# A change to a kernel

A Trainium2 kernel in raw Bass. Each change is traced through the code before it is run; then its result is given, and at the end why.

## The inputs

From the reference program:

~~~python
kernel_name = 'mk_flamingo_gated_d4_seqx_r8_f17b95'
~~~

The reference program's inputs, by name, type and shape:

~~~text
x: float32 [16, 64, 128]
ctx_1024: float32 [16, 64, 128]
mask_BxS_ff1: float32 [16, 64]
mask_BxS2_ik0: int32 [16, 64]
g_xattn: float32 [4]
g_ffn: float32 [4]
L0_ffn_gate_w: float32 [8, 128]
L0_ffn_gate_b: float32 [8]
L0_ffn_w1: float32 [8, 128, 512]
L0_ffn_b1: float32 [8, 512]
L0_ffn_w2: float32 [8, 512, 128]
L0_ffn_b2: float32 [8, 128]
L1_xattn_wq: float32 [128, 128]
L1_xattn_bq: float32 [128]
L1_xattn_wk: float32 [128, 128]
L1_xattn_bk: float32 [128]
L1_xattn_wv: float32 [128, 128]
L1_xattn_bv: float32 [128]
L1_xattn_wo: float32 [128, 128]
L1_xattn_bo: float32 [128]
L1_ffn_Wg: float32 [8, 128]
L1_ffn_W1: float32 [8, 352, 128]
L1_ffn_W2: float32 [8, 128, 352]
L1_ffn_W3: float32 [8, 352, 128]
L2_xattn_Ws: float32 [128, 128]
L2_xattn_W: float32 [128, 128]
L2_xattn_w: float32 [128, 1]
L2_xattn_b: float32 [1, 128]
L2_xattn_Wcw: float32 [1, 128]
L2_xattn_bcw: float32 [1]
L2_xattn_Wcb: float32 [1, 128]
L2_xattn_bcb: float32 [1]
L2_ffn_Wg: float32 [16, 128]
L2_ffn_W1: float32 [16, 128, 128]
L2_ffn_b1: float32 [16, 128]
L2_ffn_W2: float32 [16, 128, 128]
L2_ffn_b2: float32 [16, 128]
L2_ffn_W3: float32 [16, 128, 128]
L2_ffn_b3: float32 [16, 128]
L3_xattn_W_q: float32 [128, 128]
L3_xattn_W_k: float32 [128, 128]
L3_xattn_W_v: float32 [128, 128]
L3_xattn_W_o: float32 [128, 128]
L3_ffn_shared_up: float32 [1, 128, 512]
L3_ffn_shared_down: float32 [1, 512, 128]
L3_ffn_routed_up: float32 [8, 128, 512]
L3_ffn_routed_down: float32 [8, 512, 128]
L3_ffn_router_w: float32 [128, 8]
~~~

## The kernel

This version passes the check below. Parts that the changes do not touch are left out, as marked.

~~~python
# ... lines 1 to 3 stand in the diff
from concourse import mybir
F32 = mybir.dt.float32
F32R = mybir.dt.float32r
BF16 = mybir.dt.bfloat16
I32 = mybir.dt.int32
ACT = mybir.ActivationFunctionType
ALU = mybir.AluOpType
AX = mybir.AxisListType.X
P = 128
B, S = 16, 64
T = B * S
TILES = T // P
HALF = T // 2
HT = TILES // 2
HEADS, HD = 16, 8
# ... lines 19 to 22 left out
class Moe:
    def __init__(self, layer, experts, hidden, gated, slots, topk, ahead, routed=None):
        self.layer, self.experts, self.gated, self.slots, self.topk, self.ahead = layer, experts, gated, slots, topk, ahead
        self.routed = routed or experts
        self.hidden = hidden
        self.chunks = [(f, min(P, hidden - f)) for f in range(0, hidden, P)]
        self.n = len(self.chunks) * (2 if gated else 1)
        self.total = self.n * experts
        self.up = hidden * (2 if gated else 1)
        self.width = self.up + P * len(self.chunks)
        self.gates = 2 if gated else 1
        self.down_total = self.total + (not gated)
# ... lines 35 to 41 stand in the diff
    "p_first": {"gates": (8,), "ident": (P,), "cen": (P,)},
    "p_attn1": {"rope": (4, S), "hmask": (4,), "rmask": (4,), "abias": (7,), "attn1": (6, P), "wg0": (8,), "gb0": (8,), "mb0": (8, 5)},
    "p_rest": {"attn3": (6, P), "wg1": (8,), "wg2": (16,), "before": (4, 4), "wg3": (8,), "l2w": (2, P), "l2pad": (63,), "l2uv": (2, 158), "l2b": (3,),
               "perm": (P,), "mb2": (16, 2), "mb2out": (P,)},
    "p_bf16": {"ident16": (P,), "warm": (4 * P,)},
}
def bcast(ap, dim, count):
    shape = list(ap.shape)
    return ap.unsqueeze(dim).broadcast_to(shape[:dim] + [count] + shape[dim:])
def flamingo(nc, a, out):
    ctx = ExitStack()
    with ctx:
        def sb(name, shape, dt=F32):
            return ctx.enter_context(nc.sbuf_tensor(name, shape, dt))
        def sem(name):
            return ctx.enter_context(nc.semaphore(name))
        x = sb("x", [P, T])
        n = sb("n", [P, T])
        n_hi = sb("n_hi", [P, T], F32R)
        n_lo = sb("n_lo", [P, T], F32R)
        xc = sb("xc", [P, T])
        sq = sb("sq", [P, T])
        diag = sb("diag", [P, T])
        ctxT = sb("ctxT", [P, T])
        kT = [sb("kT1", [P, T]), sb("kT3", [P, T])]
        vblk = [sb("vblk1", [P, B, 8, 18]), sb("vblk3", [P, B, 8, 18])]
# ... lines 68 to 74 stand in the diff
        h_act = sb("h_act", [P, 2, T])
        h_hi = sb("h_hi", [P, 2, T], F32R)
        h_lo = sb("h_lo", [P, 2, T], F32R)
        g_sb = sb("g_sb", [P, 2, T])
        y_g = sb("y_g", [P, 2, T])
        packed = {}
        for name, fields in PACKS.items():
            total = sum(int(np.prod(shape)) for shape in fields.values())
            tile = sb(name, [P, total], BF16 if name == "p_bf16" else F32)
            at_col = 0
            for field, shape in fields.items():
                size = int(np.prod(shape))
# ... lines 87 to 90 left out
        ident, cen_w, tg = packed["ident"], packed["cen"], packed["gates"]
# ... lines 92 to 107 left out
        gT = sb("gT", [16, T])
        g_rows = [nc.dram_tensor(f"g_rows{m.layer}", (m.routed, T), F32, kind="Internal").ap() for m in MOES]
# ... lines 110 to 113 left out
        ps = ctx.enter_context(nc.psum_tensor("ps", [P, 8, 512], F32))
# ... lines 115 to 118 left out
        qT, aoT = xc, sq
        SCB = (2, 0)
        DOTS = (6, 5)
        KBANK = ((6, 6), (0, 2))
        VBANK = (6, 0)
        sums = work[:, 0:6 * T].rearrange("p (r c) -> p r c", r=3)
        tanhs = work[:, 6 * T:12 * T].rearrange("p (r c) -> p r c", r=3)
# ... lines 126 to 131 stand in the diff
        tg_ready, zeros = sem("tg_ready"), sem("zeros")
        dve_link, pool_link = sem("dve_link"), sem("pool_link")
        x_done = [sem("x_done0"), sem("x_done1")]
        ln = {k: sem(f"ln_{k}") for k in ("mean", "xc", "sq", "var", "eps", "rstd", "diag", "bc", "n", "hi", "lo")}
        pre = {k: sem(f"pre_{k}") for k in ("kv", "scan", "proj", "k", "v", "vcp", "txt", "txtcp", "uv", "uvcp", "wo")}
# ... lines 137 to 145 stand in the diff
            return rt[name][:, 0:TILES * width].rearrange("p (c e) -> p c e", e=width)
        def linker(eng, s):
            count = [0]
            def link(ins):
                count[0] += 1
                ins.then_inc(s, 1)
                eng.wait_ge(s, count[0])
            return link
# ... lines 154 to 167 stand in the diff
        def sum_of(g):
            b, f = g // 2, (g // 2) * S + 32 * (g % 2)
            return (sums[:, g % 3].rearrange("p (f s) -> p f s", s=S), bcast(xc[:, f:f + 32], 2, S), bcast(txt[:, b * S:(b + 1) * S], 1, 32))
        block = ctx.enter_context(nc.Block())
        @block.sync
        def _(sp):
            sp.dma_start(x[:, :], a["xT"]).then_inc(in_x, 16)
            sp.dma_start(packed["p_first"][:, :], a["p_first"]).then_inc(in_pack["p_first"], 16)
            sp.dma_start(ctxT[:, :], a["ctxT"]).then_inc(in_ctx, 16)
            sp.dma_start(packed["p_attn1"][:, :], a["p_attn1"]).then_inc(in_pack["p_attn1"], 16)
            sp.dma_start(packed["p_rest"][:, :], a["p_rest"]).then_inc(in_pack["p_rest"], 16)
            def load(m, e):
                u = e % m.slots
                if e >= m.slots:
                    low_ready(sp, m, e - m.slots, "u")
                    low_ready(sp, m, e - m.slots, "d")
# ... lines 184 to 199 stand in the diff
                    sp.dma_start(qmask[:, :], a["mask_rows"]).then_inc(in_pack["mask"], 16)
                for e in range(m.slots, 2 * m.slots):
                    load(m, e)
                sp.wait_ge(once["gT"], m.layer + 1)
                sp.dma_start(g_rows[m.layer], gT[0:m.routed, :]).then_inc(once["rows"], 16)
                sp.wait_ge(once["rows"], 16 * (m.layer + 1))
                for e in range(8):
# ... lines 207 to 217 stand in the diff
            sp.wait_ge(s_out, 32)
        @block.tensor
        def _(pe):
            def keep_busy(count, bank):
                for _ in range(count):
# ... lines 223 to 227 left out
            def norm_var(j, t):
                pe.wait_ge(ln["sq"], 2 * j + t + 1)
                for i in range(HT):
                    c = t * HT + i
                    mm = pe.matmul(ps[:, 2 + t, i:i + 1], sq[:, c * P:(c + 1) * P], var_w[:, :], start=True, stop=True)
                mm.then_inc(ln["var"], 1)
            def norm_spread(j, t):
                pe.wait_ge(ln["diag"], 2 * j + t + 1)
                pe.matmul(ps[:, 4 + t], ones_w[:, :], diag[:, half(t)], start=True, stop=True).then_inc(ln["bc"], 1)
            def logits(m, t):
                E = m.routed
                pe.wait_ge(ln["n"], 2 * (2 * m.layer + 1) + t + 1)
                for c in range(t * HT, (t + 1) * HT):
                    mm = pe.matmul(ps[:, 6, c * E:(c + 1) * E], n[:, c * P:(c + 1) * P], wg[m.layer], start=True, stop=True)
                mm.then_inc(once["logit"], 1)
            def norm(j, between=None):
# ... lines 244 to 255 left out
                pe.wait_ge(ln["xc"], 2 * j + 2)
# ... lines 257 to 271 left out
            def prepare_values(i, q, part=None):
# ... lines 273 to 275 left out
                for b in range(4 * q + 2 * (part or 0), 4 * q + (2 if part == 0 else 4)):
                    for h2 in range(2):
                        mm = pe.matmul(ps[h2 * S:(h2 + 1) * S, VBANK[i] + q % 2, (b % 4) * P:(b % 4 + 1) * P],
# ... lines 279 to 284 left out
            def prepare_weighted(r, part):
                for b in range(B // 2 * part, B // 2 * (part + 1)):
                    mm = pe.matmul(ps[:, 7, r * S:(r + 1) * S], l2uvpad[:, r, 30 - 2 * b:30 - 2 * b + P], ctxT[:, b * S:(b + 1) * S],
# ... lines 288 to 290 left out
            def attention(i):
# ... lines 292 to 302 left out
                def scores(p):
# ... lines 304 to 309 left out
                    for r in range(4):
                        cols = slice(256 * (r % 2), 256 * (r % 2) + 256)
                        for b in range(2):
                            c = p * P + b * S
                            mm = pe.matmul(ps[b * S:(b + 1) * S, SCB[p % 2] + r // 2, cols], q_rows[:, r, c:c + S],
                                           kexp[:, 2 * p + b], start=True, stop=True)
                    mm.then_inc(at["sc"], 1)
                def turn(p):
# ... lines 318 to 321 left out
                    for hp in range(8):
                        if hp % 4 == 0 and g:
                            pe.wait_ge(at["trcp"], 2 * g - 1 + hp // 4)
                        mm = pe.transpose(ps[:, 4 + hp // 4, (hp % 4) * P:(hp % 4 + 1) * P],
# ... lines 326 to 328 left out
                def values(p):
# ... lines 330 to 332 left out
                    for hp in range(8):
                        if hp % 4 == 0:
                            pe.wait_ge(at["trcp"], 2 * g + 1 + hp // 4)
                        for b in range(2):
                            mm = pe.matmul(ps[b * S:(b + 1) * S, 6, hp * 18:(hp + 1) * 18],
# ... lines 338 to 373 left out
            def pair_sums():
# ... lines 375 to 378 left out
                for g in range(2 * B):
# ... lines 380 to 392 left out
                    for q in range(4):
                        mm = pe.matmul(ps[32 * q:32 * q + 32, DOTS[g // B]], l2pad[:, 31 - g:63 - g],
                                       tanhs[:, g % 3, q * 512:(q + 1) * 512], start=(g % B == 0), stop=(g % B == B - 1))
                    mm.then_inc(x2["dot"], 1)
# ... lines 397 to 403 left out
            def moe(m):
                s, L = mo[m.layer], m.layer
                N, E = m.n, m.routed
                def wap(w, e, lo, size, rows=P):
                    at_col = (e % m.slots) * m.width + lo
                    return w[0:rows, at_col:at_col + size]
                def products(dst, e, lo, size, rows, hi, low, first=True, last=True):
                    passes = [(w_hi, hi), (w_hi, low), (w_lo, hi)]
                    for c, (wt, mv) in enumerate(passes):
                        for i in range(len(dst)):
                            mm = pe.matmul(dst[i], wap(wt, e, lo, size, rows), mv[i],
                                           start=(first and c == 0), stop=(last and c == 2))
                    return mm
                def up(step):
                    e, k, sl = step // N, step % N, step % 2
                    if k == 0:
# ... lines 420 to 425 stand in the diff
                                      [n_hi[:, half(t)] for t in range(2)], [n_lo[:, half(t)] for t in range(2)])
                    else:
                        f, size = m.chunks[k // 2]
                        t = k % 2
                        for i in range(2):
                            mm = products([ps[0:size, 2 * sl + i]], e, i * m.hidden + f, size, P, [n_hi[:, half(t)]], [n_lo[:, half(t)]])
                    mm.then_inc(s["hid"], 1)
# ... lines 433 to 442 stand in the diff
                            pe.wait_ge(s["gate"], m.gates * (e - 2) + k + 1)
# ... lines 444 to 451 stand in the diff
                        return
                    hv = [[h[0:size, step % 2, half(t)] for t in range(2)] for h in (h_hi, h_lo)]
                    if step == m.total - 1:
                        for t in range(2):
                            products([ps[:, acc + t]], e, m.up + ci * P, P, size, [hv[0][t]], [hv[1][t]], **ends).then_inc(s["h_used"], 1)
                    else:
                        products([ps[:, acc + t] for t in range(2)], e, m.up + ci * P, P, size, hv[0], hv[1], **ends).then_inc(s["h_used"], 1)
                def turn_gates():
                    pe.wait_ge(once["w"], L + 1)
                    w = route_view("w", E)
                    for c in range(TILES):
                        mm = pe.transpose(ps[0:E, 6 + c // HT, (c % HT) * P:(c % HT + 1) * P], w[:, c], ident)
                    mm.then_inc(once["gtr"], 1)
                def out_bias():
# ... lines 466 to 471 stand in the diff
                    pe.wait_ge(ln["lo"], 2 * L + 1)
                    up(0)
                logits(m, 1)
                pe.wait_ge(ln["lo"], 2 * L + 2)
                if not m.gated:
# ... lines 477 to 492 stand in the diff
            pe.wait_ge(in_pack["p_first"], 16)
            pe.wait_ge(consts, 1)
            norm(0)
# ... lines 496 to 517 left out
        def _(act):
            def norm_square(j, t):
                act.wait_ge(ln["mean"], 2 * j + t + 1)
                act.activation(sq[:, half(t)], ps[:, t], ACT.Square).then_inc(ln["sq"], 1)
            def norm_copy(j, t):
                act.copy(xc[:, half(t)], ps[:, t]).then_inc(ln["xc"], 1)
            def norm_high(j, t):
                act.wait_ge(ln["n"], 2 * j + t + 1)
                act.copy(n_hi[:, half(t)], n[:, half(t)]).then_inc(ln["hi"], 1)
# ... lines 527 to 534 left out
            def norm_rest(j):
                norm_square(j, 1)
                norm_copy(j, 1)
                for t in range(2):
# ... lines 539 to 544 stand in the diff
                o = u * m.width
                act.copy(w_hi[:, o:o + m.up], w_f32[:, o:o + m.up]).then_inc(s["whu"], 1)
            def split_hi_down(m, e):
                s, u = mo[m.layer], e % m.slots
                if e >= m.slots:
                    act.wait_ge(s["h_used"], m.n * (e - m.slots + 1))
                o = u * m.width
                act.copy(w_hi[:, o + m.up:o + m.width], w_f32[:, o + m.up:o + m.width]).then_inc(s["whd"], 1)
# ... lines 553 to 561 stand in the diff
                    act.copy(txt[:, half(t)], ps[:, 6 + t]).then_inc(pre["txtcp"], 1)
            def attention(i):
                base = PAIRS * i
                def out_copy(p):
# ... lines 566 to 568 left out
                    else:
                        ins = act.copy(aoT[:, p * P:(p + 1) * P], ps[:, 7, 0:P])
# ... lines 571 to 576 left out
                for p in range(PAIRS):
# ... lines 578 to 583 left out
                    for hh in range(2):
# ... lines 585 to 587 left out
                        act.copy(p_tr[:, p % 2, half(hh)], ps[:, 4 + hh]).then_inc(at["trcp"], 1)
# ... lines 589 to 600 left out
            def pair_sums():
                for g in range(2 * B):
# ... lines 603 to 609 left out
                    else:
                        act.wait_ge(x2["sumA"], g + 1 - of_pool)
                    if g >= 3:
                        act.wait_ge(x2["dot"], g - 2)
# ... lines 614 to 620 stand in the diff
                N, E = m.n, m.routed
                if L == 2:
                    act.wait_ge(once["logit"], 2 * (m.layer + 1))
                    act.activation(route_view("e", E), ps[:, 6, 0:TILES * E].rearrange("p (c e) -> p c e", e=E), ACT.Sigmoid).then_inc(once["e"], 1)
                else:
                    act.wait_ge(once["cur"], (1, 2, 0, 3)[m.layer])
                    act.activation(route_view("e", E), route_view("cur", E), ACT.Exp).then_inc(once["e"], 1)
                def hidden(step):
                    e, k, sl = step // N, step % N, step % 2
                    act.wait_ge(s["hid"], step + 1)
                    if not m.gated:
                        if step >= 2:
                            act.wait_ge(s["lo"], step - 1)
# ... lines 634 to 642 stand in the diff
                def high(step):
                    if not m.gated:
                        sl = step % 2
                        act.wait_ge(s["act"], step + 1)
                        if step >= 2:
                            act.wait_ge(s["h_used"], step - 1)
# ... lines 649 to 658 stand in the diff
                    act.copy(gT[0:E, :], ps[0:E, 6:8].rearrange("p a c -> p (a c)")).then_inc(once["gT"], 1)
                def next_weights(step, up_at, down_at):
                    for at_step, split in ((up_at, split_hi_up), (down_at, split_hi_down)):
                        e = (step - at_step) // N + m.slots
# ... lines 663 to 676 stand in the diff
                            hidden(step)
                        if step >= 1:
                            high(step - 1)
                        if step == 4:
                            copy_gates()
                        next_weights(step, N, N + 3)
                else:
                    for step in range(m.total):
                        hidden(step)
# ... lines 686 to 692 left out
            act.activation(diag[:, :], ctxT[:, :], ACT.Square).then_inc(pre["kv"], 1)
# ... lines 694 to 714 left out
        def _(dve):
# ... lines 716 to 729 left out
                dve.tensor_tensor(n_lo[:, half(t)], n[:, half(t)], n_hi[:, half(t)].bitcast(F32), ALU.subtract).then_inc(ln["lo"], 1)
# ... lines 731 to 756 left out
            def prepare_values(i, q):
# ... lines 758 to 761 left out
                for h2 in range(2):
                    rows = slice(64 * h2, 64 * h2 + 64)
                    src = ps[rows, VBANK[i] + q % 2].rearrange("p (b h c d) -> p (b h) c d", b=4, h=8, c=2)[:, :, h2]
                    dst = vblk[i][rows, 4 * q:4 * q + 4].rearrange("p b h (c d) -> p (b h) c d", c=2)[:, :, h2, 0:8]
# ... lines 766 to 833 left out
            def scale_rows(t, r):
                dve.wait_ge(x2["tw"], 2 * t + r + 1)
                rows = slice(t * P // 2, (t + 1) * P // 2)
# ... lines 837 to 845 left out
            def pair_sums():
                for t in range(2):
                    dve.wait_ge(x2["feat"], t + 1)
                    dve.tensor_scalar(xc[:, half(t)], ps[:, t], l2b[:, 0:1], None, ALU.add).then_inc(x2["fb"], 1)
                dve.wait_ge(x2["fb"], 2)
                dve.wait_ge(pre["txtcp"], 2)
                for g in range(2 * B):
# ... lines 853 to 856 left out
                    if g == 3:
                        dve.tensor_scalar(wqk3[:, 5], wqk3[:, 5], tg[:, 3:4], None, ALU.mult).then_inc(pre["wo"], 1)
# ... lines 859 to 882 left out
                for r in range(2):
                    weigh(1, r)
                norm_diag(5, 0)
                for r in range(2):
# ... lines 887 to 907 stand in the diff
                    dve.wait_ge(once["e"], m.layer + 1)
                    e4 = e.rearrange("p c (g k) -> p c g k", g=4)
                    cur4 = cur.rearrange("p c (g k) -> p c g k", g=4)
                    best, rank = rt_m[:, 2, 0:4 * TILES], rt_m[:, 3, 0:4 * TILES]
                    best, rank = (v.rearrange("p (c g) -> p c g", g=4) for v in (best, rank))
                    link(dve.tensor_reduce(best, e4, AX, ALU.max))
                    higher, same = (route_view(k, 16).rearrange("p c (g k) -> p c g k", g=4) for k in ("above", "equal"))
# ... lines 915 to 941 stand in the diff
                                  ALU.subtract).then_inc(s[f"wl{part}"], 1)
# ... lines 943 to 949 stand in the diff
                    dve.wait_ge(s["act"], step + 1)
                    b3 = moe_bias[2][:, e, 1:2] if L == 2 else 0.0
# ... lines 952 to 959 stand in the diff
                    if m.gated:
                        size = m.chunks[step % N // 2][1]
                        at_slot = (slice(0, size), (step % 4) // 2, half(step % 2))
                        src = h_part[step % parts][0:size]
                    else:
                        at_slot = (slice(0, P), step % 2)
                        src = h_act[:, step % 2]
                    dve.tensor_tensor(h_lo[at_slot], src, h_hi[at_slot].bitcast(F32), ALU.subtract).then_inc(s["lo"], 1)
                def gate(e, t=None):
                    acc, toks = acc_bank(m, e), slice(0, T) if t is None else half(t)
                    yy = ps[:, acc:acc + 2].rearrange("p a c -> p (a c)") if t is None else ps[:, acc + t]
                    dst, g = y_g[:, e % 2, toks], g_all[:, e % 8, toks]
                    dve.wait_ge(s["h_used"], N * (e + 1) if t is None else N * e + N - 1 + t)
                    dve.wait_ge(g_in[e % 8], g_loads(m, e))
                    if L == 0:
                        dve.scalar_tensor_tensor(dst, yy, moe_bias[0][:, e, 4:5], g, ALU.add, ALU.mult).then_inc(s["gate"], 1)
                    else:
                        dve.tensor_tensor(dst, yy, g, ALU.mult).then_inc(s["gate"], 1)
                def accumulate(e):
                    dve.wait_ge(s["gate"], m.gates * (e + 1))
                    if L == 3 and e == 0:
                        dve.wait_ge(s["xn"], 1)
                    if e:
                        dve.wait_ge(s["acc"], e)
                    dve.tensor_tensor(x[:, :], x[:, :], y_g[:, e % 2], ALU.add).then_inc(s["acc"], 1)
                lg = ps[:, 6, 0:TILES * E].rearrange("p (c e) -> p c e", e=E)
                cur = route_view("cur", E)
                if L == 0:
                    dve.wait_ge(once["logit"], 2 * (m.layer + 1))
                    link(dve.tensor_tensor(route_view("lg", E), lg, bcast(gb0, 1, TILES), ALU.add))
                    lg = route_view("lg", E)
                if L != 2:
                    dve.wait_ge(once["logit"], 2 * (m.layer + 1))
                    link(dve.tensor_reduce(rt_m[:, 3, 0:TILES], lg, AX, ALU.max))
                    dve.tensor_tensor(cur, lg, bcast(rt_m[:, 3, 0:TILES], 2, E), ALU.subtract).then_inc(once["cur"], 1)
                    dve.wait_ge(once["cur"], (1, 2, 0, 3)[L])
                def at_expert(step, first):
                    return (step - first) // N if step >= first and (step - first) % N == 0 else None
                def next_weights(step, up_at, down_at):
                    for at_step, part in ((up_at, "u"), (down_at, "d")):
                        e = at_expert(step, at_step)
# ... lines 1001 to 1016 stand in the diff
                    return
                if m.gated:
                    product(0)
                    route(m)
                    product(1)
                    weigh_chosen(m)
                    low(0)
                    for step in range(2, m.total + 1):
                        if step < m.total:
# ... lines 1026 to 1035 left out
                else:
                    route(m)
                    weigh_chosen(m)
                    for step in range(m.total):
                        low(step)
                        if L == 3 and step == 1:
                            dve.scalar_tensor_tensor(x[:, :], n[:, :], tg[:, 7:8], x[:, :], ALU.mult, ALU.add).then_inc(s["xn"], 1)
# ... lines 1043 to 1050 left out
                dve.wait_ge(s["acc"], e)
                for t in range(2):
                    dve.wait_ge(s["h_used"], m.down_total - 1 + t)
                    yy, xh, dst = ps[:, acc_bank(m, e) + t], x[:, half(t)], y_g[:, e % 2, half(t)]
                    if e >= E:
                        dve.scalar_tensor_tensor(xh, yy, tg[:, 4 + L:5 + L], xh, ALU.mult, ALU.add).then_inc(x_done[t], 1)
# ... lines 1057 to 1073 left out
            dve.tensor_tensor_scan(h_act[:, 1], h_act[:, 0], diag[:, :], 0.0, ALU.mult, ALU.add).then_inc(pre["scan"], 1)
# ... lines 1075 to 1083 left out
            dve.tensor_scalar(wqk1[:, 5], wqk1[:, 5], tg[:, 1:2], None, ALU.mult).then_inc(pre["wo"], 1)
# ... lines 1085 to 1101 left out
            moe(MOES[3])
        @block.gpsimd
        def _(pool):
            link = linker(pool, pool_link)
            def norm(j):
                for t in range(2):
                    r = slice(t * HT, (t + 1) * HT)
                    pool.wait_ge(ln["eps"], 2 * j + t + 1)
# ... lines 1110 to 1115 stand in the diff
                        pool.wait_ge(s[f"wh{part}"], e + 1)
                        pool.tensor_tensor(w_lo[:, o + c0:o + c1], w_f32[:, o + c0:o + c1], w_hi[:, o + c0:o + c1].bitcast(F32),
                                           ALU.subtract).then_inc(s[f"wl{part}_first"], 1)
            def expand_keys(i, q):
                src = kT[i][:, 4 * q * S:4 * (q + 1) * S].rearrange("p (b k) -> p b k", b=4)
                pool.tensor_tensor(kexp[:, 4 * q:4 * q + 4], bcast(src, 2, 4), bcast(bcast(hmask, 2, S), 1, 4), ALU.mult).then_inc(at["kexp"], 1)
# ... lines 1122 to 1158 left out
def constants():
# ... lines 1160 to 1169 left out
    scale = 1.0 / np.sqrt(HD)
# ... lines 1171 to 1173 left out
    c["before"] = np.tile(np.tril(np.ones((4, 4), np.float32), -1).reshape(1, 16), (P, 1))
# ... lines 1175 to 1181 left out
def kernel(**inputs):
# ... lines 1183 to 1186 left out
    def rows(v):
# ... lines 1188 to 1235 left out
~~~

## The check

Each version is built for the chip and then run in the instruction-level simulator with its race detector on. The run must end, and the outputs must be finite and agree with the reference within bounds. A version can fail by a data race, a semaphore race, a deadlock, NaN or inf, wrong values, a read of memory that it has not written, or a refusal by the build. The simulator fills memory that was never written with NaN and refuses most reads of bytes that still belong to an earlier tile.

## Change 1, to the kernel above

~~~diff
--- before.py
+++ after.py
@@ -1,3 +1,4 @@
+import itertools
 from contextlib import ExitStack
 import numpy as np
 import concourse.bass as bass
@@ -35,7 +36,7 @@
 MOES = [
     Moe(0, 8, 512, False, 2, 2, 2),
     Moe(1, 8, 352, True, 2, 2, 3),
-    Moe(2, 16, 128, True, 5, 4, 7),
+    Moe(2, 16, 128, True, 8, 4, 14),
     Moe(3, 9, 512, False, 2, 2, 2, routed=8),
 ]
 PACKS = {
@@ -68,7 +69,7 @@
         txt = sb("txt", [P, T])
         uv = sb("uv", [P, 2, S])
         work = sb("work", [P, 12 * T])
-        wslot = max(m.width * m.slots for m in MOES)
+        wslot = max(m.width * m.slots for m in MOES if m.layer != 2)
         w_f32 = sb("w_f32", [P, wslot])
         w_hi = sb("w_hi", [P, wslot], F32R)
         w_lo = sb("w_lo", [P, wslot], F32R)
@@ -126,6 +127,15 @@
         g_all = work[:, 4 * T:12 * T].rearrange("p (e t) -> p e t", e=8)
         h_part = [h_act[:, i // 2, (i % 2) * HALF:(i % 2 + 1) * HALF] for i in range(4)]
         h_part += [y_g[:, i // 2, (i % 2) * HALF:(i % 2 + 1) * HALF] for i in range(4)]
+        h_part += [spare[:, half_at:half_at + HALF] for spare in (txt, xc, sq, diag) for half_at in (0, HALF)]
+        STAGE, SPREAD_BY_PE = 4, 2
+        def up2_f32(e):
+            return w_f32[:, (e % STAGE) * 2 * P:(e % STAGE + 1) * 2 * P]
+        def up2(w, e):
+            return w[:, (e % 8) * 2 * P:(e % 8 + 1) * 2 * P]
+        def down2(e):
+            at_col = STAGE * 2 * P + (e % 8) * P
+            return w_f32[:, at_col:at_col + P]
         in_x, in_ctx = sem("in_x"), sem("in_ctx")
         in_pack = {name: sem(f"in_{name}") for name in (*PACKS, "mask")}
         consts = sem("consts")
@@ -137,9 +147,10 @@
         at = {k: sem(f"at_{k}") for k in ("q", "qT", "q_rows_lo", "q_rows_hi", "kexp", "sc", "max", "sub", "exp", "tr", "trcp", "pv", "ao", "aot", "aocp", "proj")}
         x2 = {k: sem(f"x2_{k}") for k in ("feat", "fb", "sumA", "sumB", "tanh", "dot", "soft", "exp", "wb", "tw", "d", "bc")}
         once = {k: sem(f"rt_{k}") for k in ("logit", "cur", "e", "w", "gtr", "gT", "rows")}
-        mo = [{k: sem(f"m{m.layer}_{k}") for k in ["hid", "act", "hi", "lo", "h_used", "whu", "whd", "wlu", "wld", "wlu_first", "wld_first"]
-              + ["mul"] * m.gated + (["scaled"] if m.layer == 2 else ["gate", "acc"]) + ["xn"] * (m.layer == 3)} for m in MOES]
-        w_in = [[sem(f"w{m.layer}_in{u}") for u in range(m.slots)] for m in MOES]
+        mo = [{k: sem(f"m{m.layer}_{k}") for k in ["hid", "act", "h_used", "whu", "wlu", "wlu_first"] + ["mul"] * m.gated
+              + (["scaled", "sel"] if m.layer == 2 else ["hi", "lo", "whd", "wld", "wld_first", "gate", "acc"]) + ["xn"] * (m.layer == 3)} for m in MOES]
+        w_in = [[sem(f"w{m.layer}_in{u}") for u in range(m.slots if m.layer != 2 else 0)] for m in MOES]
+        w2_up_in, w2_down_in = [sem(f"w2_up_in{u}") for u in range(STAGE)], [sem(f"w2_down_in{u}") for u in range(8)]
         g_in = [sem(f"g_in{e}") for e in range(8)]
         s_out = sem("s_out")
         def route_view(name, width):
@@ -154,14 +165,17 @@
         def half(t):
             return slice(t * HALF, (t + 1) * HALF)
         def g_loads(m, e):
-            before = sum(-(-(o.routed - e % 8) // 8) for o in MOES[:m.layer])
-            return 16 * (before + e // 8 + 1)
+            def by_dma(o):
+                return range(SPREAD_BY_PE if o.layer == 2 else 0, o.routed)
+            before = sum(len([x for x in by_dma(o) if x % 8 == e % 8]) for o in MOES[:m.layer])
+            return 16 * (before + len([x for x in by_dma(m) if x % 8 == e % 8 and x <= e]))
         def low_ready(eng, m, e, part):
             s = mo[m.layer]
-            if e < m.slots:
+            first = STAGE if m.layer == 2 else m.slots
+            if e < first:
                 eng.wait_ge(s[f"wl{part}_first"], e + 1)
             else:
-                eng.wait_ge(s[f"wl{part}"], e - m.slots + 1)
+                eng.wait_ge(s[f"wl{part}"], e - first + 1)
         def acc_bank(m, e):
             return 4 if m.layer == 2 else 4 + 2 * (e % 2)
         POOL_SUMS = [g for g in range(2 * B) if (g % 3 == 2 if g < 12 else g % 2 == 1)]
@@ -184,16 +198,50 @@
                 dst = w_f32[:, u * m.width:(u + 1) * m.width]
                 src = a[f"w{m.layer}"][bass.ds(e, 1)].rearrange("e p w -> (e p) w")
                 sp.dma_start(dst, src).then_inc(w_in[m.layer][u], 16)
+            def load_up2(e):
+                m = MOES[2]
+                if e >= STAGE:
+                    low_ready(sp, m, e - STAGE, "u")
+                src = a["w2"][bass.ds(e, 1), :, 0:m.up].rearrange("e p w -> (e p) w")
+                sp.dma_start(up2_f32(e), src).then_inc(w2_up_in[e % STAGE], 16)
+            def load_down2(e):
+                m = MOES[2]
+                if e >= 8:
+                    sp.wait_ge(mo[2]["h_used"], 2 * (e - 7))
+                src = a["w2"][bass.ds(e, 1), :, m.up:m.width].rearrange("e p w -> (e p) w")
+                sp.dma_start(down2(e), src).then_inc(w2_down_in[e % 8], 16)
             def spread(m, e):
-                if e >= 8:
+                if e >= 8 and not (m.layer == 2 and e < 8 + SPREAD_BY_PE):
                     sp.wait_ge(mo[m.layer]["scaled"], 2 * (e - 7))
                 sp.dma_start(g_all[:, e % 8], g_rows[m.layer][e:e + 1, :].broadcast_to([P, T])).then_inc(g_in[e % 8], 16)
             for m in MOES:
                 if m.layer:
                     last = MOES[m.layer - 1]
                     low_ready(sp, last, last.experts - 1, "u")
-                    low_ready(sp, last, last.experts - 1, "d")
+                    if m.layer != 3:
+                        low_ready(sp, last, last.experts - 1, "d")
+                if m.layer == 2:
+                    for e in range(STAGE):
+                        load_up2(e)
+                    for e in range(8):
+                        load_down2(e)
+                    for e in range(STAGE, 12):
+                        load_up2(e)
+                    sp.wait_ge(once["gT"], 3)
+                    sp.dma_start(g_rows[2], gT[0:16, :]).then_inc(once["rows"], 16)
+                    sp.wait_ge(once["rows"], 16 * 3)
+                    for e in range(SPREAD_BY_PE, 8 + SPREAD_BY_PE):
+                        spread(m, e)
+                    for e in range(12, 16):
+                        load_up2(e)
+                    for e in range(8, 16):
+                        load_down2(e)
+                        if e + SPREAD_BY_PE < 16:
+                            spread(m, e + SPREAD_BY_PE)
+                    continue
                 for e in range(m.slots):
+                    if m.layer == 3 and e == 1:
+                        sp.wait_ge(mo[2]["h_used"], last.total)
                     load(m, e)
                 if m.layer == 0:
                     sp.dma_start(packed["p_bf16"][:, :].bitcast(mybir.dt.uint16), a["p_bf16"]).then_inc(in_pack["p_bf16"], 16)
@@ -207,11 +255,6 @@
                     spread(m, e)
                 for e in range(2 * m.slots, m.experts):
                     load(m, e)
-                    if m.layer == 2 and e < 16:
-                        spread(m, e - 2)
-                if m.layer == 2:
-                    for e in range(14, 16):
-                        spread(m, e)
             for t in range(2):
                 sp.wait_ge(x_done[t], 8)
                 sp.dma_start(out[:, half(t)], x[:, half(t)]).then_inc(s_out, 16)
@@ -420,6 +463,15 @@
                         low_ready(pe, m, e, "u")
                     if step >= 2:
                         pe.wait_ge(s["mul" if m.gated else "act"], step - 1)
+                    if L == 2:
+                        for i in range(2):
+                            hi, lo = (up2(w, e)[:, i * P:(i + 1) * P] for w in (w_hi, w_lo))
+                            dst = ps[:, 2 * sl + i]
+                            pe.matmul(dst, hi, n_hi[:, half(k)], start=True, stop=False)
+                            pe.matmul(dst, hi, n_lo[:, half(k)], start=False, stop=False)
+                            mm = pe.matmul(dst, lo, n_hi[:, half(k)], start=False, stop=True)
+                        mm.then_inc(s["hid"], 1)
+                        return
                     if not m.gated:
                         f, size = m.chunks[k]
                         mm = products([ps[0:size, 2 * sl + t] for t in range(2)], e, f, size, P,
@@ -433,10 +485,16 @@
                 def down(step):
                     e, k = step // N, step % N
                     acc = acc_bank(m, e)
+                    if L == 2:
+                        if k == 0:
+                            pe.wait_ge(w2_down_in[e % 8], 16 * (e // 8 + 1))
+                        pe.wait_ge(s["scaled"], step + 1)
+                        pe.matmul(ps[:, acc + k], down2(e), h_part[step % 16], start=False, stop=(e == m.experts - 1)).then_inc(s["h_used"], 1)
+                        return
                     pe.wait_ge(s["lo"], step + 1)
                     if k == 0:
                         low_ready(pe, m, e, "d")
-                    if L != 2 and k < m.gates:
+                    if k < m.gates:
                         if e == 1:
                             pe.wait_ge(once["gT"], L + 1)
                         if e >= 2:
@@ -444,8 +502,6 @@
                     ci = k // 2 if m.gated else k
                     f, size = m.chunks[ci]
                     ends = {"first": ci == 0, "last": ci == len(m.chunks) - 1}
-                    if L == 2:
-                        ends = {"first": False, "last": e == m.experts - 1}
                     if m.gated:
                         hv = [[h[0:size, (step % 4) // 2, half(step % 2)]] for h in (h_hi, h_lo)]
                         products([ps[:, acc + k % 2]], e, m.up + ci * P, P, size, hv[0], hv[1], **ends).then_inc(s["h_used"], 1)
@@ -466,6 +522,10 @@
                     pe.wait_ge(once["gT"], L + 1)
                     for t in range(2):
                         pe.matmul(ps[:, 4 + t], packed["mb2out"][0:E, :], gT[0:E, half(t)], start=True, stop=False)
+                def spread_gate(e, t):
+                    if e:
+                        pe.wait_ge(s["scaled"], 2 * (e - 1) + t + 1)
+                    pe.matmul(ps[:, 6 + t], ident[0:E, e:e + 1].broadcast_to([E, P]), gT[0:E, half(t)], start=True, stop=True).then_inc(s["sel"], 1)
                 if L == 0:
                     logits(m, 0)
                 if m.gated:
@@ -477,16 +537,20 @@
                     up(0)
                 for step in range(1, m.ahead):
                     up(step)
-                    if L == 2 and step == 5:
+                    if L == 2 and step == 11:
                         turn_gates()
                 if L == 2:
                     out_bias()
+                    for t in range(2):
+                        spread_gate(0, t)
                 for step in range(m.total):
                     if step + m.ahead < m.total:
                         up(step + m.ahead)
                     if L == 1 and step == 0:
                         turn_gates()
                     down(step)
+                    if L == 2 and step + 2 < 2 * SPREAD_BY_PE:
+                        spread_gate((step + 2) // 2, step % 2)
                     if not m.gated and step == 0:
                         turn_gates()
             pe.wait_ge(in_x, 16)
@@ -539,6 +603,12 @@
                     norm_high(j, t)
             def split_hi_up(m, e):
                 s, u = mo[m.layer], e % m.slots
+                if m.layer == 2:
+                    act.wait_ge(w2_up_in[e % STAGE], 16 * (e // STAGE + 1))
+                    if e >= 8:
+                        act.wait_ge(s["hid"], 2 * (e - 7))
+                    act.copy(up2(w_hi, e), up2_f32(e)).then_inc(s["whu"], 1)
+                    return
                 act.wait_ge(w_in[m.layer][u], 16 * (e // m.slots + 1))
                 if e >= m.slots:
                     act.wait_ge(s["hid"], m.n * (e - m.slots + 1))
@@ -553,9 +623,10 @@
             def first_weights(m):
                 if m.layer:
                     act.wait_ge(mo[m.layer - 1]["h_used"], MOES[m.layer - 1].down_total)
-                for e in range(m.slots):
+                for e in range(STAGE if m.layer == 2 else m.slots):
                     split_hi_up(m, e)
-                    split_hi_down(m, e)
+                    if m.layer != 2:
+                        split_hi_down(m, e)
             def prepare_text():
                 for t in range(2):
                     act.wait_ge(pre["txt"], t + 1)
@@ -614,7 +685,11 @@
                     act.activation(tanhs[:, g % 3], sums[:, g % 3], ACT.Tanh).then_inc(x2["tanh"], 1)
                 norm_square(5, 0)
                 norm_copy(5, 0)
+                for e in range(STAGE, STAGE + 2):
+                    split_hi_up(MOES[2], e)
                 softmax_exp(1)
+                for e in range(STAGE + 2, 8):
+                    split_hi_up(MOES[2], e)
                 weights_tanh(1)
             def moe(m):
                 s, L = mo[m.layer], m.layer
@@ -634,9 +709,9 @@
                         kw = {"bias": moe_bias[0][:, e, k:k + 1]} if L == 0 else {}
                         act.activation(h_act[:, sl], ps[:, 2 * sl:2 * sl + 2].rearrange("p a c -> p (a c)"), ACT.Gelu, **kw).then_inc(s["act"], 1)
                         return
-                    parts = 8 if L == 2 else 4
+                    parts = 16 if L == 2 else 4
                     if step >= parts:
-                        act.wait_ge(s["lo"], step - parts + 1)
+                        act.wait_ge(s["h_used" if L == 2 else "lo"], step - parts + 1)
                     size = m.chunks[k // 2][1]
                     kw = {"bias": moe_bias[2][:, e, 0:1]} if L == 2 else {}
                     act.activation(h_part[step % parts][0:size], ps[0:size, 2 * sl], ACT.Silu, **kw).then_inc(s["act"], 1)
@@ -649,10 +724,10 @@
                         act.copy(h_hi[:, sl], h_act[:, sl]).then_inc(s["hi"], 1)
                         return
                     size = m.chunks[step % N // 2][1]
-                    act.wait_ge(s["scaled" if L == 2 else "mul"], step + 1)
+                    act.wait_ge(s["mul"], step + 1)
                     if step >= 4:
                         act.wait_ge(s["h_used"], step - 3)
-                    src = h_part[step % (8 if L == 2 else 4)][0:size]
+                    src = h_part[step % 4][0:size]
                     act.copy(h_hi[0:size, (step % 4) // 2, half(step % 2)], src).then_inc(s["hi"], 1)
                 def copy_gates():
                     act.wait_ge(once["gtr"], L + 1)
@@ -663,14 +738,12 @@
                         if (step - at_step) % N == 0 and m.slots <= e < m.experts:
                             split(m, e)
                 if L == 2:
-                    for step in range(m.total + 5):
-                        if step < m.total:
-                            hidden(step)
-                        if step == 5:
+                    for step in range(m.total):
+                        hidden(step)
+                        if step == 11:
                             copy_gates()
-                        if step >= 5:
-                            high(step - 5)
-                        next_weights(step, 3, 9)
+                        if step % 2 and 8 <= (step + 9) // 2 < m.experts:
+                            split_hi_up(m, (step + 9) // 2)
                 elif m.gated:
                     for step in range(m.total + 1):
                         if step < m.total:
@@ -887,21 +960,24 @@
                     scale_rows(1, r)
                 norm_out(5, 0)
                 update(1)
-            def top(cur, count, width, chosen):
+            def top(cur, count, width, chosen, between):
                 top8, need = route_view("top8", 8), rt_m[:, 1, 0:TILES]
                 above, equal, rank = (route_view(k, width) for k in ("above", "equal", "rank"))
                 for c in range(TILES):
                     ins = dve.max(top8[:, c], cur[:, c])
                 link(ins)
+                between()
                 least = bcast(top8[:, :, count - 1], 2, width)
                 dve.tensor_tensor(equal, cur, least, ALU.is_equal)
                 link(dve.tensor_tensor(above, cur, least, ALU.is_gt))
                 dve.tensor_reduce(need, above, AX, ALU.add)
+                between()
                 link(dve.tensor_tensor_scan(rt["rank"][:, 0:TILES * width], starts[width][:, :], rt["equal"][:, 0:TILES * width], 0.0, ALU.mult, ALU.add))
                 link(dve.tensor_tensor(rank, rank, bcast(need, 2, width), ALU.add))
+                between()
                 link(dve.scalar_tensor_tensor(equal, rank, float(count), equal, ALU.is_le, ALU.mult))
                 link(dve.tensor_tensor(chosen, above, equal, ALU.add))
-            def route(m, between=None):
+            def route(m, between=lambda: None):
                 E = m.routed
                 e, cur, w, chosen = (route_view(k, E) for k in ("e", "cur", "w", "chosen"))
                 if m.layer == 2:
@@ -915,27 +991,35 @@
                     mine, others = bcast(best, 3, 4), bcast(best, 2, 4)
                     dve.tensor_tensor(higher, others, mine, ALU.is_gt)
                     link(dve.tensor_tensor(same, others, mine, ALU.is_equal))
+                    between()
                     link(dve.tensor_tensor(same, same, bcast(packed["before"], 1, TILES), ALU.mult))
                     link(dve.tensor_tensor(same, same, higher, ALU.add))
+                    between()
                     link(dve.tensor_reduce(rank, same, AX, ALU.add))
                     link(dve.tensor_scalar(rank, rank, 1.5, -4.0, ALU.is_gt, ALU.mult))
                     link(dve.tensor_tensor(cur4, e4, bcast(rank, 3, 4), ALU.add))
                     between()
-                    top(cur, 4, 16, chosen)
+                    top(cur, 4, 16, chosen, between)
                 else:
-                    top(cur, m.topk, E, chosen)
-            def weigh_chosen(m):
+                    top(cur, m.topk, E, chosen, between)
+            def weigh_chosen(m, between=lambda: None):
                 s, L, E = mo[m.layer], m.layer, m.routed
                 e, w, chosen = (route_view(k, E) for k in ("e", "w", "chosen"))
                 dve.wait_ge(once["e"], m.layer + 1)
                 total, inv = rt_m[:, 0, 0:TILES], rt_m[:, 1, 0:TILES]
                 link(dve.tensor_tensor(w, e, chosen, ALU.mult))
+                between()
                 link(dve.tensor_reduce(total, e if L == 3 else w, AX, ALU.add))
                 link(dve.reciprocal(inv, total))
+                between()
                 link(dve.tensor_scalar(inv, inv, tg[:, 4 + L:5 + L], 2.5 if L == 2 else 1.0, ALU.mult, ALU.mult))
                 dve.tensor_tensor(w, w, bcast(inv, 2, E), ALU.mult).then_inc(once["w"], 1)
             def split_lo(m, e, part):
                 s, o = mo[m.layer], (e % m.slots) * m.width
+                if m.layer == 2:
+                    dve.wait_ge(s["whu"], e + 1)
+                    dve.tensor_tensor(up2(w_lo, e), up2_f32(e), up2(w_hi, e).bitcast(F32), ALU.subtract).then_inc(s["wlu"], 1)
+                    return
                 c0, c1 = (0, m.up) if part == "u" else (m.up, m.width)
                 dve.wait_ge(s[f"wh{part}"], e + 1)
                 dve.tensor_tensor(w_lo[:, o + c0:o + c1], w_f32[:, o + c0:o + c1], w_hi[:, o + c0:o + c1].bitcast(F32),
@@ -943,7 +1027,7 @@
             def moe(m):
                 s, L = mo[m.layer], m.layer
                 N, E = m.n, m.routed
-                parts = 8 if L == 2 else 4
+                parts = 16 if L == 2 else 4
                 def product(step):
                     e, sl, size = step // N, step % 2, m.chunks[step % N // 2][1]
                     h = h_part[step % parts][0:size]
@@ -952,8 +1036,12 @@
                     dve.scalar_tensor_tensor(h, ps[0:size, 2 * sl + 1], b3, h, ALU.add, ALU.mult).then_inc(s["mul"], 1)
                 def scale(step):
                     e, h = step // N, h_part[step % parts]
+                    dve.wait_ge(s["mul"], step + 1)
+                    if e < SPREAD_BY_PE:
+                        dve.wait_ge(s["sel"], step + 1)
+                        dve.tensor_tensor(h, h, ps[:, 6 + step % 2], ALU.mult).then_inc(s["scaled"], 1)
+                        return
                     dve.wait_ge(g_in[e % 8], g_loads(m, e))
-                    dve.wait_ge(s["mul"], step + 1)
                     dve.tensor_tensor(h, h, g_all[:, e % 8, half(step % 2)], ALU.mult).then_inc(s["scaled"], 1)
                 def low(step):
                     dve.wait_ge(s["hi"], step + 1)
@@ -1001,16 +1089,23 @@
                         if e is not None and e + m.slots < m.experts:
                             split_lo(m, e + m.slots, part)
                 if L == 2:
-                    route(m, lambda: (product(0), product(1)))
-                    weigh_chosen(m)
-                    for step in range(2, m.total + 6):
+                    steps = itertools.count()
+                    def ahead():
+                        step = next(steps)
+                        product(step)
+                        if step % 2 and STAGE + step // 2 < m.experts:
+                            split_lo(m, STAGE + step // 2, "u")
+                    route(m, ahead)
+                    weigh_chosen(m, ahead)
+                    for step in steps:
                         if step < m.total:
                             product(step)
-                        if 5 <= step < m.total + 5:
-                            scale(step - 5)
-                        if step >= 6:
-                            low(step - 6)
-                        next_weights(step, 4, 10)
+                            if step % 2 and STAGE + step // 2 < m.experts:
+                                split_lo(m, STAGE + step // 2, "u")
+                        if 0 <= step - 12 < m.total:
+                            scale(step - 12)
+                        if step == m.total + 11:
+                            break
                     for t in range(2):
                         dve.wait_ge(s["h_used"], m.total - 1 + t)
                         dve.tensor_tensor(x[:, half(t)], ps[:, 4 + t], x[:, half(t)], ALU.add).then_inc(x_done[t], 1)
@@ -1110,6 +1205,11 @@
                     pool.tensor_tensor(rstd[:, r], var_eps[:, r], minus_half[:, r], ALU.pow).then_inc(ln["rstd"], 1)
             def first_weights(m):
                 s = mo[m.layer]
+                if m.layer == 2:
+                    for e in range(STAGE):
+                        pool.wait_ge(s["whu"], e + 1)
+                        pool.tensor_tensor(up2(w_lo, e), up2_f32(e), up2(w_hi, e).bitcast(F32), ALU.subtract).then_inc(s["wlu_first"], 1)
+                    return
                 for e in range(m.slots):
                     o = e * m.width
                     for part, c0, c1 in (("u", 0, m.up), ("d", m.up, m.width)):
~~~

### Trace

1. Hunks in order.
 - `itertools` is imported. MOES[2] becomes slots 8, ahead 14; `wslot` skips layer 2.
 - `h_part` grows to 16 half tiles (adds txt, xc, sq, diag). `up2_f32`, `up2`, `down2` carve w_f32, w_hi and w_lo.
 - Semaphores: layer 2 loses hi, lo, whd, wld, wld_first and gains sel; `w2_up_in` (4) and `w2_down_in` (8) are new.
 - `g_loads` and `low_ready` count differently. SP gets a layer-2 schedule ending in `continue`.
 - PE: layer-2 `up`, fp32 `down`, `spread_gate` into banks 6 and 7, `turn_gates` after step 11.
 - ACT: `split_hi_up` for layer 2, early splits inside `pair_sums`, a new loop without `high`.
 - DVE: `between` calls in `route`, `top` and `weigh_chosen`; `split_lo`; `scale` lags by 12. Pool: layer-2 `first_weights`.

2. Do the carved columns fit? Layer 1 has width 704+384=1088, times 2 is 2176; layers 0 and 3 give 2048. So `wslot`=2176, and the old layer 2 (1920) never set it. Staging ends at 4·256=1024, down ends at 1024+8·128=2048, and `up2` ends at 8·256=2048. All lie inside. About three semaphores are added net, far from the 256 that the Trainium skill gives.

3. Weight staging. `load_up2(4)` reuses stage 0 after `wlu_first`>=1. Pool raises that after waiting `whu`>=1, so both readers are done. `load_up2(8)` needs `wlu`>=1 (first=4, 8-4=4, 4-4+1=1), which is DVE's `split_lo(4)`. `load_up2(15)` needs `wlu`>=8, which is split_lo(11). The `w2_up_in[0]` waits are 16, 32, 48 and 64, and each load follows the earlier reader.

4. Reuse of w_hi and w_lo slots. `split_hi_up(8)` waits `hid`>=2, so up steps 0 and 1 are finished. `split_lo(8)` waits `whu`>=9 and inherits that order. For e=15: `hid`>=16, expert 7 finished. Closed.

5. How many `ahead` calls happen before the gates exist? `route` makes two in the group ranking, one before `top`, three in `top`; `weigh_chosen` makes two. That is eight, steps 0 to 7, with split_lo 4, 5, 6, 7 at steps 1, 3, 5, 7. The count then goes on at 8. The lag test gives scale(0) at 12 and scale(31) at 43, where `step == m.total + 11` breaks. No step is lost. The other layers receive a default lambda, so `between()` is callable.

6. Can routing lock up? PE up(7) waits `mul`>=6, and product(5) lies within the eight calls. up(8) needs wlu>=1, set at DVE step 1. `turn_gates` follows up(11), which needs `mul`>=10; DVE has emitted `once["w"]` before product(8). ACT does hidden(11), then `copy_gates`; PE issues up(12), up(13), and `out_bias` waits gT. hidden(11)'s own wait is only for up(11). No cycle.

7. ACT's splits in its loop: step 7 splits expert 8, step 21 splits 15. Expert 8 needs load_up2(8), hence DVE step 1. DVE wants split_lo(8) at step 9, after ACT's step 7. Expert 12 at ACT step 15 needs load 12, which SP issues after gT (ACT step 11) and wlu>=5 (DVE step 9). Those are earlier. Closed.

8. Steady state. DVE product(s) needs up(s), issued at PE trip s-14 after down(s-15), which needs scale(s-15), done at DVE step s-3. For s=16: down(0) and down(1) need scale(0) and scale(1), steps 12 and 13. ACT hidden(16) waits `h_used`>=1, which is down(0). At s=31, down(16) needs scale(16) at step 28. The pipeline advances.

9. `spread_gate`. The first two calls follow `out_bias`, whose gT wait covers ACT's read of banks 6 and 7. `spread_gate(1,0)` waits scaled>=1, so DVE has read bank 6; `spread_gate(1,1)` waits scaled>=2. `sel` reaches 4; scale(3) waits 4. scale(2) at DVE step 14 needs down(0), which needs scale(0), and up(14), which needs mul>=13. Good. The stationary operand repeats column e of `ident` over 128 columns, K=16, so the product copies row e of gT in fp32. The result is 512 columns, one bank. `scale` has a single PSUM input, which the Trainium skill allows for VectorE.

10. Open groups in banks 4 and 5 come from `out_bias` with start=True; every `down` uses start=False. The Trainium skill says a first_mm clears only its own bank, and `up` (0-3) and `spread_gate` (6, 7) stay away. `down2(e)` and `h_part` are both fp32, so products keep full width. x_done waits 31 and 32, the last write to each bank.

11. Gate DMAs. Layer 2 spreads 2 to 15. Slot 0 holds e=8 and slot 1 holds e=9, with no earlier layer-2 reader, so skipping the wait is harmless. e=10 waits scaled>=6, expert 2 done. `g_loads`: slot 0, layer 3 gives 16·(1+1+1+1)=64; slot 2 gives 80. Both match the increments. The first spread waits on gT, so earlier readers of `work` on PE and ACT are ordered.

12. Down slots: `load_down2(8)` waits h_used>=2, e=15 waits 16; PE waits 16 then 32 on `w2_down_in`. SP meets spread(15) (scaled>=16) before load_down2(14), and down(28) comes much later. Layer 3: e=0 writes columns 0 to 1023 after wlu>=12, which is exactly experts 4 to 15; e=1 writes the down area after `h_used`>=32. The removed "d" wait is replaced by that line.

13. Are txt, xc, sq and diag free at hidden(8)? Its `hid`>=9 follows both ln["lo"] halves, so norm_out has read xc, and PE has passed norm_var and norm_spread. txt readers fed the sums that ACT consumed before. Afterwards, norm 6 half 0 touches parts 10, 12, 14, last read by down(26), down(28), down(30); x_done[0] follows h_used>=31. Half 1 follows 32.

14. Early splits in ACT `pair_sums`: split_hi_up(4) needs load_up2(4), hence Pool's `first_weights(MOES[2])`. The call sites on ACT and Pool are left out. Nothing printed puts them after norm 5, so no fault can be named there.

15. Weighing: storage, counts and lags agree everywhere printed. The riskiest access is the reuse of the 16 half tiles, closed by `act.wait_ge(s["h_used" if L == 2 else "lo"], step - parts + 1)`; the remaining risk is a deadlock through the unseen call sites of step 14. The forecast is a pass.

Verdict before the run: it passes the check (chance of passing: 84 in 100).

### Result

The version passed the check. It also gave the right result on a Trainium2 chip.

## Why change 1 passed

A near version deadlocked:

~~~text
DeadlockException: Deadlock detected!
simulate(): machine quiescent with 55 timeline(s) still parked — deadlock:
  core 0 I-146: parked on SemWait { wait: SyncWait { sync_type: semaphore, id: 169, ant_name: Some("rt_gT"), wait_mode: sem_ge_imm, wait_value: Some(3), wait_reg: None }, receive_overhead_ns: 0 }
  core 0 I-2203: parked on SemWait { wait: SyncWait { sync_type: semaphore, id: 204, ant_name: Some("m2_mul"), wait_mode: sem_ge_imm, wait_value: Some(9), wait_reg: None }, receive_overhead_ns: 29 }
~~~

From that version to this one:

~~~diff
--- before.py
+++ after.py
@@ -226,5 +226,5 @@
                     for e in range(8):
                         load_down2(e)
-                    for e in range(STAGE, 8):
+                    for e in range(STAGE, 12):
                         load_up2(e)
                     sp.wait_ge(once["gT"], 3)
@@ -233,6 +233,7 @@
                     for e in range(SPREAD_BY_PE, 8 + SPREAD_BY_PE):
                         spread(m, e)
+                    for e in range(12, 16):
+                        load_up2(e)
                     for e in range(8, 16):
-                        load_up2(e)
                         load_down2(e)
                         if e + SPREAD_BY_PE < 16:
~~~

The easiest place to break was the order on SP: which up weights it requests before `sp.wait_ge(once["gT"], 3)`. ACT raises gT in `copy_gates()` at step 11, but calls `split_hi_up(m, (step + 9) // 2)` for expert 8 at step 7 and expert 9 at step 9. Each first waits `w2_up_in[e % STAGE]` (48 for both), so loads 8 and 9 must precede the gT wait. `for e in range(STAGE, 12):` does that. Loads 4 to 7 wait for `wlu_first` 1 to 4, raised by Pool; loads 8 to 11 need wlu 1 to 4, raised by DVE at steps 1, 3, 5 and 7. Expert 10 is split only after `copy_gates()`.

The near version stopped at `range(STAGE, 8)` and loaded 8 onward after gT. The message shows the wait for `rt_gT` at 3 (likely SP's; `out_bias` waits the same value) and one for `m2_mul` at 9, which fits PE in up(10), since `step - 1` is 9. So product(8) never ran. Likely ACT stood at expert 8's weights before hidden(8), so up(11) and `turn_gates()` were never reached. ACT's parked wait is not among the two lines printed. The deciding rule comes from the code: each engine here issues its waits in program order.

The trace in hindsight. The forecast was right. Steps 6 and 7 decided it: step 7 places "step 7 splits expert 8" and ties it to load_up2(8) and DVE step 1, which is the near version's broken link. It does not name expert 9 at ACT step 9, also before `copy_gates()`; load 9 needs wlu>=2 from DVE step 3, so the conclusion stands. Step 6 calls "No cycle" before the ACT splits are traced; step 7 supplies them. One remark is false: step 2 calls the semaphores far from 256. The message gives `m2_mul` the id 204, and the declarations after it, counted on in order, end with `s_out` at 247, so little room is left; the net of three is right, the build accepted it, and the verdict stands. Step 14 rested on left-out call sites for the early splits in `pair_sums`; the pass settles that doubt for deadlock, and the chip run gave the right result.

To carry over. When weight loads share a DMA-issuing queue with a wait on a late result, list every load whose consumer, in its own engine's program order, comes before the instruction that produces that result. Each of those loads must be issued ahead of the wait, and its own slot-reuse waits must be satisfiable by then.
